# A change to a kernel

A Trainium2 kernel in raw Bass. Each change is traced through the code before it is run; then its result is given, and at the end why.

## The inputs

From the reference program:

~~~python
kernel_name = 'mk_hybrid_d2_jaxref_r8_736aa7'
~~~

The reference program's inputs, by name, type and shape:

~~~text
L0_attn_a_x: float32 [8, 256, 128]
L0_attn_a_W_q: float32 [64, 128]
L0_attn_a_W_k: float32 [64, 128]
L0_attn_a_W_v: float32 [1024, 128]
L0_attn_a_W_nudge: float32 [16, 4, 4]
L0_attn_a_chamber_bonus: float32 [16, 16]
L0_attn_a_W_out: float32 [128, 1024]
L0_attn_a_simple_roots: float32 [4, 4]
L0_attn_b_Wq: float32 [128, 1024]
L0_attn_b_Wk: float32 [128, 512]
L0_attn_b_Wv: float32 [128, 512]
L0_attn_b_Wo: float32 [1024, 128]
L0_ffn_W1: float32 [8, 128, 512]
L0_ffn_b1: float32 [8, 512]
L0_ffn_W2: float32 [8, 512, 128]
L0_ffn_b2: float32 [8, 128]
L0_ffn_Wr: float32 [128, 8]
L0_ffn_br: float32 [8]
L1_attn_a_b: float32 [256, 256]
L1_attn_a_Wqkv: float32 [128, 384]
L1_attn_a_bqkv: float32 [384]
L1_attn_a_Wout: float32 [128, 128]
L1_attn_a_bout: float32 [128]
L1_attn_b_ln_w: float32 [128]
L1_attn_b_ln_b: float32 [128]
L1_attn_b_Wq: float32 [128, 128]
L1_attn_b_Wk: float32 [128, 128]
L1_attn_b_Wv: float32 [128, 256]
L1_attn_b_conv_q: float32 [128, 4]
L1_attn_b_conv_k: float32 [128, 4]
L1_attn_b_conv_v: float32 [256, 4]
L1_attn_b_Wb: float32 [128, 4]
L1_attn_b_Wa: float32 [128, 4]
L1_attn_b_A_log: float32 [4]
L1_attn_b_dt_bias: float32 [4]
L1_attn_b_Wg: float32 [128, 256]
L1_attn_b_norm_w: float32 [64]
L1_attn_b_Wo: float32 [256, 128]
L1_ffn_w_gate: float32 [352, 128]
L1_ffn_w_up: float32 [352, 128]
L1_ffn_w_down: float32 [128, 352]
~~~

## The kernel

This version passes the check below. Parts that the changes do not touch are left out, as marked.

~~~python
from contextlib import ExitStack
import numpy as np
import concourse.bass as bass
from concourse import mybir
from concourse.alu_op_type import AluOpType as ALU
F32 = mybir.dt.float32
BF16 = mybir.dt.bfloat16
I32 = mybir.dt.int32
U32 = mybir.dt.uint32
ACT = mybir.ActivationFunctionType
AX = mybir.AxisListType.X
P = 128
D = 128
B, T = 8, 256
NT = B * T // P
TB = T // P
EPS = 1e-5
STAGES = list(range(8))
class Chain:
    def __init__(self, engine, semaphore):
        self.engine, self.semaphore, self.count = engine, semaphore, 0
    def __call__(self, instruction):
        self.count += 1
        instruction.then_inc(self.semaphore, 1)
        self.engine.wait_ge(self.semaphore, self.count)
class Scope:
    def __init__(self, nc, ctx, name):
        self.nc, self.ctx, self.name, self.sems = nc, ctx, name, []
    def sb(self, name, shape, dt=F32):
        return self.ctx.enter_context(self.nc.sbuf_tensor(f"{self.name}_{name}", shape, dt))
    def ps(self, name, shape, dt=F32):
        return self.ctx.enter_context(self.nc.psum_tensor(f"{self.name}_{name}", shape, dt))
    def sem(self, name):
        if not self.sems:
            self.ctx.callback(self.clear)
        self.sems.append(self.nc.alloc_semaphore(name=f"{self.name}_{name}"))
        return self.sems[-1]
# ... lines 38 to 43 stand in the diff
        made = s.sem("made")
        block = ctx.enter_context(nc.Block())
        @block.sync
        def _(sp):
            sp.dma_start(g.x[:], dram["x"].rearrange("(n p) d -> p n d", p=P)).then_inc(g.x_loaded, 16)
            for name, tile, src in g.loads:
                if name not in g.groups:
                    continue
                sp.dma_start(tile, src).then_inc(g.loaded[name], 16)
        @block.gpsimd
        def _(pool):
            nc.gpsimd.memset(g.ident[:], 0.0).then_inc(made, 1)
            nc.gpsimd.memset(g.ones[:], 1.0).then_inc(made, 1)
            nc.gpsimd.memset(g.neg_half[:], -0.5).then_inc(made, 1)
            pool.wait_ge(made, 3)
            nc.gpsimd.affine_select(out=g.ident[:], in_=g.ident[:], compare_op=ALU.not_equal, fill=1.0,
                                    base=0, pattern=[[-1, P]], channel_multiplier=1).then_inc(made, 1)
            nc.gpsimd.affine_select(out=g.strict[:], in_=g.ones[:], compare_op=ALU.is_gt, fill=0.0,
                                    base=0, pattern=[[1, P]], channel_multiplier=-1).then_inc(made, 1)
            nc.gpsimd.memset(g.mask_b[:], -1.0e30).then_inc(made, 1)
            pool.wait_ge(made, 6)
            nc.gpsimd.affine_select(out=g.mask_b[:], in_=g.mask_b[:], compare_op=ALU.is_gt, fill=0.0,
                                    base=0, pattern=[[1, P]], channel_multiplier=-1).then_inc(made, 1)
            nc.gpsimd.tensor_copy(g.ident_b[:], g.ident[:]).then_inc(made, 1)
            nc.gpsimd.iota(g.iota_i[:, 0:32], pattern=[[1, 32]], base=0, channel_multiplier=0).then_inc(made, 1)
            pool.wait_ge(made, 9)
        @block.vector
        def _(dve):
            dve.wait_ge(made, 9)
            nc.vector.tensor_copy(g.iota[:], g.iota_i[:, 0:32]).then_inc(made, 1)
def norm_block(nc, g, name, src, dst, dstT, gain=None, shift=None):
    GROUP = 4
    with ExitStack() as ctx:
# ... lines 77 to 82 left out
        chain, var_ready, rstd_ready, normed, turned, stored = map(
            s.sem, ("chain", "var_ready", "rstd_ready", "normed", "turned", "stored"))
        block = ctx.enter_context(nc.Block())
        @block.vector
        def _(dve):
            dve.wait_ge(g.x_loaded, 16)
            for n in range(NT):
                nc.vector.bn_stats(stats[:, n, :], src[:, n, :]).then_inc(chain, 1)
            dve.wait_ge(chain, NT)
            for n in range(NT):
                nc.vector.bn_aggr(moments[:, n, :], stats[:, n, :]).then_inc(chain, 1)
            dve.wait_ge(chain, 2 * NT)
            nc.vector.tensor_scalar(var_eps[:], moments[:, :, 1], EPS, None, ALU.add).then_inc(var_ready, 1)
            dve.wait_ge(rstd_ready, 1)
            for n in range(NT):
                nc.vector.tensor_scalar(dst[:, n, :], src[:, n, :], moments[:, n, 0:1], rstd[:, n:n + 1],
                                        ALU.subtract, ALU.mult).then_inc(normed, 1)
        @block.gpsimd
        def _(pool):
            pool.wait_ge(var_ready, 1)
            nc.gpsimd.tensor_tensor(rstd[:], var_eps[:], g.neg_half[:, 0:NT], ALU.pow).then_inc(rstd_ready, 1)
        if dstT is not None:
            @block.tensor
            def _(pe):
                for n in range(NT):
                    pe.wait_ge(normed, n + 1)
                    nc.tensor.transpose(tp[:, n // GROUP, n % GROUP * P:n % GROUP * P + P], dst[:, n, :],
                                        g.ident[:]).then_inc(turned, 1)
            @block.scalar
            def _(act):
                if gain is not None:
                    act.wait_ge(g.loaded["L1b"], 16 * g.n_loads["L1b"])
                for c in range(NT // GROUP):
                    act.wait_ge(turned, GROUP * (c + 1))
                    nc.scalar.activation(dstT[:, c * GROUP * P:(c + 1) * GROUP * P], tp[:, c, :], ACT.Identity,
                                         scale=1.0 if gain is None else gain,
                                         bias=0.0 if shift is None else shift).then_inc(stored, 1)
                act.wait_ge(stored, NT // GROUP)
E_, F_ = 8, 512
NS = NT + E_ - 1
FC = F_ // P
def route_block(nc, g, r):
    with ExitStack() as ctx:
# ... lines 126 to 152 left out
        chain, logits_ready, centred, exps_ready, onehot_ready, counts_ready = map(
            s.sem, ("chain", "logits_ready", "centred", "exps_ready", "onehot_ready", "counts_ready"))
        block = ctx.enter_context(nc.Block())
        @block.tensor
        def _(pe):
            pe.wait_ge(g.loaded["moe"], 16 * g.n_loads["moe"])
            for n in range(NT):
                ins = nc.tensor.matmul(lg[:, n, :], lhsT=g.xnT[:, n * P:(n + 1) * P], rhs=g.Wr[:],
                                       start=True, stop=True)
            ins.then_inc(logits_ready, 1)
            pe.wait_ge(onehot_ready, 1)
            nc.tensor.matmul(pre[:], lhsT=g.strict[:], rhs=oh[:], start=True, stop=True)
            nc.tensor.matmul(tot[:], lhsT=g.ones[:], rhs=oh[:], start=True, stop=True).then_inc(counts_ready, 1)
        @block.scalar
        def _(act):
            act.wait_ge(centred, 1)
            nc.scalar.activation(ex[:], first[:], ACT.Exp).then_inc(exps_ready, 1)
        @block.vector
        def _(dve):
# ... lines 172 to 179 left out
            nc.vector.tensor_tensor(first[:], L[:], mxb, ALU.subtract).then_inc(centred, 1)
# ... lines 181 to 210 left out
def experts_block(nc, g, r):
    with ExitStack() as ctx:
# ... lines 213 to 222 left out
        ps_t = s.ps("ps_t", [P, 2, F_])
        ps_y = s.ps("ps_y", [P, 2, F_])
        (scattered, sorted_in, x_turned, xT_ready, h_ready, hb_ready, gelu_ready, h_turned, hT_ready,
         y_ready, y_biased, y_out, gathered, zeroed) = map(s.sem, (
             "scattered", "sorted_in", "x_turned", "xT_ready", "h_ready", "hb_ready", "gelu_ready", "h_turned",
             "hT_ready", "y_ready", "y_biased", "y_out", "gathered", "zeroed"))
        block = ctx.enter_context(nc.Block())
        QUARTER = 6
        parts = [(a, min(a + QUARTER, NS)) for a in range(0, NS, QUARTER)]
        @block.gpsimd
        def _(pool):
            if r.tag == "0":
                nc.gpsimd.memset(xs[:], 0.0).then_inc(zeroed, 1)
                pool.wait_ge(zeroed, 1)
                pool.dma_start(g.sorted_x.rearrange("(n p) d -> p n d", p=P), xs[:]).then_inc(scattered, 16)
                pool.wait_ge(scattered, 16)
            z = 16 if r.tag == "0" else 0
            for n in range(NT):
                pool.indirect_dma_start(out=g.sorted_x, out_offset=bass.IndirectOffsetOnAxis(ap=r.slot[:, n:n + 1], axis=0),
                                        in_=g.xn[:, n, :], in_offset=None).then_inc(scattered, 16)
            pool.wait_ge(y_out, 16 * NS)
            for n in range(NT):
                pool.indirect_dma_start(out=yg[:, n, :], out_offset=None, in_=g.sorted_y,
                                        in_offset=bass.IndirectOffsetOnAxis(ap=r.slot[:, n:n + 1], axis=0)
                                        ).then_inc(gathered, 16)
        @block.sync
        def _(sp):
            z = 16 if r.tag == "0" else 0
            sp.wait_ge(scattered, 16 * NT + z)
            for k, (a, c) in enumerate(parts):
                sp.dma_start(xs[:, a:c, :], g.sorted_x.rearrange("(n p) d -> p n d", p=P)[:, a:c, :]).then_inc(sorted_in, 16)
            for j in range(NS):
                sp.wait_ge(y_biased, j + 1)
                sp.dma_start(g.sorted_y[j * P:(j + 1) * P, :], ys[:, j, :]).then_inc(y_out, 16)
        @block.tensor
        def _(pe):
            def up(j):
                pe.wait_ge(sorted_in, 16 * len(parts))
                if j >= 1:
                    pe.wait_ge(xT_ready, j)
                nc.tensor.transpose(ps_x[:, 0, 0:P], xs[:, j, :], g.ident[:]).then_inc(x_turned, 1)
# ... lines 264 to 292 left out
        def _(act):
            for j in range(NS):
                act.wait_ge(hb_ready, j + 1)
                if j >= 2:
                    act.wait_ge(h_turned, j - 1)
                nc.scalar.activation(h[:, j % 2, :], hb[:, j % 2, :], ACT.Gelu).then_inc(gelu_ready, 1)
                act.wait_ge(h_turned, j + 1)
                if j >= 2:
                    act.wait_ge(y_ready, j - 1)
                nc.scalar.activation(hT[:, j % 2, :, :].rearrange("p c k -> p (c k)"), ps_t[:, j % 2, :], ACT.Copy).then_inc(hT_ready, 1)
# ... lines 303 to 342 left out
H_, DH, DV = 16, 4, 64
GR = 4
HG = H_ // GR
def chamber_prepare_block(nc, g, a):
    HD = H_ * DH
    with ExitStack() as ctx:
# ... lines 349 to 355 stand in the diff
        lerp = s.sb("lerp", [P, NT * H_, 8])
        dif = s.sb("dif", [P, NT * H_, 4])
        bT = s.sb("bT", [P, T])
        mT = s.sb("mT", [P, T])
        pq = s.ps("pq", [P, 4, 512])
        pt = s.ps("pt", [P, 4, 512])
        (chain, qk_ready, squared, n2_ready, rn_ready, qkn_ready, turned, qkT_ready, nudged, sigmoid_ready,
         bonus_ready, bonus_turned, max_ready, max_turned, done) = map(s.sem, (
             "chain", "qk_ready", "squared", "n2_ready", "rn_ready", "qkn_ready", "turned", "qkT_ready", "nudged",
             "sigmoid_ready", "bonus_ready", "bonus_turned", "max_ready", "max_turned", "done"))
        block = ctx.enter_context(nc.Block())
        bank = lambda n: (n // 4, slice(n % 4 * P, n % 4 * P + P))
        pqv = pq[:].rearrange("p a (b c) -> p (a b) c", c=P)
        @block.tensor
        def _(pe):
# ... lines 371 to 376 left out
            for n in range(NT):
                c, sl = bank(n)
                nc.tensor.transpose(pt[:, c, sl], a.qk[:, n, :], g.ident[:]).then_inc(turned, 1)
# ... lines 380 to 385 left out
            for j in range(TB):
                ins = nc.tensor.transpose(pt[:, 0, j * P:(j + 1) * P],
                                          a.bonus[:, j].rearrange("p b h -> p (b h)"), g.ident[:])
            ins.then_inc(bonus_turned, 1)
            pe.wait_ge(max_ready, 1)
            for j in range(TB):
                ins = nc.tensor.transpose(pt[:, 1, j * P:(j + 1) * P], mT[:, j * P:(j + 1) * P], g.ident[:])
            ins.then_inc(max_turned, 1)
        @block.scalar
# ... lines 395 to 412 stand in the diff
            dve.wait_ge(g.loaded["L0a"], 16 * g.n_loads["L0a"])
            cb = g.cb[:].rearrange("p (h c) -> p h c", h=H_)
            link(nc.vector.tensor_tensor(cbd[:], cb[:, :, 8:16], cb[:, :, 0:8], ALU.subtract))
            dve.wait_ge(squared, 1)
# ... lines 417 to 422 stand in the diff
            dve.wait_ge(squared, 2)
# ... lines 424 to 429 stand in the diff
                                         pqv[:, :, 0:HD].rearrange("p n (h d) -> p n h d", d=DH),
                                         norm2[:, 0:NT * H_].rearrange("p (n h) -> p n h", n=NT).unsqueeze(3).to_broadcast([P, NT, H_, DH]),
                                         ALU.mult))
            sgv = sig[:].rearrange("p (n h) r -> p n h r", n=NT)
            lv = lerp[:].rearrange("p (n h) c -> p n h c", n=NT)
            for n in range(NT):
                nc.vector.tensor_tensor(lv[:, n], cbd[:], sgv[:, n, :, 3:4].to_broadcast([P, H_, 8]), ALU.mult).then_inc(chain, 1)
                link.count += 1
            dve.wait_ge(chain, link.count)
            for n in range(NT):
                nc.vector.tensor_tensor(lv[:, n], lv[:, n], cb[:, :, 0:8], ALU.add).then_inc(chain, 1)
                link.count += 1
            dve.wait_ge(chain, link.count)
            for rbit in (2, 1, 0):
                w = 1 << rbit
                link(nc.vector.tensor_tensor(dif[:, :, 0:w], lerp[:, :, w:2 * w], lerp[:, :, 0:w], ALU.subtract))
                link(nc.vector.tensor_tensor(dif[:, :, 0:w], dif[:, :, 0:w], sig[:, :, rbit:rbit + 1].to_broadcast([P, NT * H_, w]), ALU.mult))
                if rbit:
                    link(nc.vector.tensor_tensor(lerp[:, :, 0:w], lerp[:, :, 0:w], dif[:, :, 0:w], ALU.add))
            by_tile = lambda m: m[:, :, 0].rearrange("p (b j h) -> p b j h", b=B, j=TB)
            nc.vector.tensor_tensor(a.bonus[:].rearrange("p j b h -> p b j h"), by_tile(lerp), by_tile(dif), ALU.add).then_inc(bonus_ready, 1)
            dve.wait_ge(bonus_turned, 1)
            link(nc.vector.tensor_copy(bT[:], pt[:, 0, 0:T]))
            nc.vector.tensor_tensor_scan(mT[:], bT[:], bT[:], -3.0e38, ALU.max, ALU.max).then_inc(max_ready, 1)
# ... lines 454 to 465 stand in the diff
        o = s.sb("o", [P, 2, TB, H_ * DV])
        oT = s.sb("oT", [P, 8, T])
        ps_s = s.ps("ps_s", [P, SR, 512])
        o_banks = s.ps("ps_o", [P, 2, 512])
        ps_o = [o_banks[:, k, 0:TB * 2 * (DV + 1)].rearrange("p (j h v) -> p j h v", j=TB, h=2) for k in range(2)]
        ps_t = s.ps("ps_t", [P, 2, 512])
# ... lines 472 to 480 stand in the diff
        NV = TB * 2
        NO = TB * 2
        @block.gpsimd
        def _(pool):
# ... lines 485 to 501 stand in the diff
                for h in range(H_):
                    i = b * H_ + h
                    pool.wait_ge(expd, i + 1)
                    diag = pr[:, i % SR, :].rearrange("p (a c) -> p a c", c=P)[:, 0:3:2, :]
                    nc.gpsimd.affine_select(out=diag, in_=diag, compare_op=ALU.is_ge, fill=0.0, base=0,
                                            pattern=[[0, 2], [1, P]], channel_multiplier=-1).then_inc(masked, 1)
                if b + 2 < B:
                    widen(b + 2)
# ... lines 510 to 516 stand in the diff
                        if i % NW >= 2:
                            pe.wait_ge(w_stored, i - 1)
                        elif b >= 1:
                            pe.wait_ge(w_stored, NW * b)
# ... lines 521 to 528 stand in the diff
                        i = NV * b + 2 * j + c
                        if i:
                            pe.wait_ge(v_stored, i)
                        if b >= 2 and c == 0 and j == 0:
                            pe.wait_ge(added, TB * (b - 1))
# ... lines 534 to 536 left out
            def scores(b, h):
                i = b * H_ + h
                if h == 0:
                    pe.wait_ge(w_stored, NW * (b + 1))
                if i >= SR:
                    pe.wait_ge(expd, i - SR + 1)
                t, r = h // GR, slice(h % GR * 32, h % GR * 32 + 32)
                kT, qT = wideT[r, b % 2, 1, t, :], wideT[r, b % 2, 0, t, :]
                nc.tensor.matmul(ps_s[:, i % SR, 0:T], lhsT=kT[:, 0:P], rhs=qT[:, 0:T], start=True, stop=True)
                nc.tensor.matmul(ps_s[:, i % SR, T:T + P], lhsT=kT[:, P:T], rhs=qT[:, P:T], start=True, stop=True).then_inc(scored, 1)
            def values(b, h):
                i = b * H_ + h
                if h == 0:
                    pe.wait_ge(v_stored, NV * (b + 1))
                    pe.wait_ge(kept, 1)
                pe.wait_ge(masked, i + 1)
                k = i // 2
                if k >= 2 and h % 2 == 0:
                    pe.wait_ge(o_ready, k - 1)
# ... lines 556 to 560 left out
            def project(b):
                pe.wait_ge(o_ready, PAIRS * (b + 1))
                for j in range(TB):
                    for c in range(2):
                        i = NO * b + 2 * j + c
                        if i % 2 == 0:
                            pe.wait_ge(w_stored, NW * min(b + 2, B))
                        if i >= 2 and i % 4 >= 2:
                            pe.wait_ge(o_stored, i - 1)
                        for q in range(4):
                            ins = nc.tensor.transpose(ps_t[:, i % 2, q * P:(q + 1) * P],
                                                      o[:, b % 2, j, (4 * c + q) * P:(4 * c + q + 1) * P], g.ident[:])
                        ins.then_inc(o_turned, 1)
                for j in range(TB):
                    pe.wait_ge(o_stored, NO * b + 2 * j + 2)
                    pe.wait_ge(v_stored, NV * min(b + 2, B))
                    if b or j:
                        pe.wait_ge(added, TB * b + j)
# ... lines 579 to 581 left out
                    ins.then_inc(proj, 1)
            prepare(0)
            for b in range(B):
# ... lines 585 to 589 left out
                if b + 1 < B:
# ... lines 591 to 593 left out
        def _(act):
            def prepare(b):
                for i in range(NW * b, NW * b + NW):
                    act.wait_ge(w_turned, i + 1)
                    qk, j = divmod(i % NW, TB)
                    if b >= 2 and i % NW == 0:
                        act.wait_ge(scored, H_ * (b - 1))
                    nc.scalar.activation(wideT[:, b % 2, qk, :, j * P:(j + 1) * P], ps_t[:, i % 2, :].rearrange("p (t c) -> p t c", t=HG),
# ... lines 602 to 610 left out
            for b in range(B):
# ... lines 612 to 617 left out
                if b + 1 < B:
                    prepare(b + 1)
                for i in range(NO * b, NO * b + NO):
                    j, c = divmod(i % NO, 2)
                    act.wait_ge(o_turned, i + 1)
                    if b and i % NO == 0:
                        act.wait_ge(proj, TB * b)
                    nc.scalar.activation(oT[:, 4 * c:4 * c + 4, j * P:(j + 1) * P],
                                         ps_t[:, i % 2, :].rearrange("p (q c) -> p q c", q=4), ACT.Copy).then_inc(o_stored, 1)
# ... lines 627 to 633 stand in the diff
                    if b >= 2 and pair == 0:
                        dve.wait_ge(o_turned, NO * (b - 1))
                    link(nc.vector.reciprocal(rden[:, k % 2], ps_o[k % 2][:, :, :, DV]))
                    nc.vector.tensor_tensor(o[:, b % 2, :, pair * 2 * DV:(pair + 1) * 2 * DV].rearrange("p j (h v) -> p j h v", v=DV),
                                            ps_o[k % 2][:, :, :, 0:DV], rden[:, k % 2].unsqueeze(3).to_broadcast([P, TB, 2, DV]),
                                            ALU.mult).then_inc(o_ready, 1)
                for j in range(TB):
                    dve.wait_ge(proj, TB * b + j + 1)
                    n = b * TB + j
                    nc.vector.tensor_tensor(g.x[:, n, :], ps_v[:, 0:D], g.x[:, n, :], ALU.add).then_inc(added, 1)
def chamber_attention(nc, g):
    with ExitStack() as ctx:
        s = Scope(nc, ctx, "ch")
        norm_block(nc, g, "chln", g.x, g.xn, g.xnT)
        a = type("Chamber", (), {})()
# ... lines 649 to 654 stand in the diff
    with ExitStack() as ctx:
        s = Scope(nc, ctx, "at" + tag)
        NQK = heads + kv_heads
        BK = (NQK + 1) // 2
# ... lines 659 to 679 left out
        (qk_made, rotated, qk_ready, v_made, v_ready, scored, maxed, expd, inverted, scaled, p_turned,
         pT_ready, summed, oT_ready, proj, added, chain) = map(s.sem, (
             "qk_made", "rotated", "qk_ready", "v_made", "v_ready", "scored", "maxed", "expd", "inverted", "scaled",
             "p_turned", "pT_ready", "summed", "oT_ready", "proj", "added", "chain"))
        block = ctx.enter_context(nc.Block())
        N = B * heads
        ahead = lambda b: b + 1
        span = lambda j: slice(0, C0) if j == 0 else slice(C0, SW)
        @block.tensor
        def _(pe):
            pe.wait_ge(g.loaded[w.group], 16 * g.n_loads[w.group])
            def prepare(b):
                for c in range(BK):
# ... lines 693 to 695 left out
                    for u in range(2 * c, min(2 * c + 2, NQK)):
                        ins = nc.tensor.matmul(ps_q[:, u % 2 * T:(u % 2 + 1) * T], lhsT=w.qk[:, u * D:(u + 1) * D],
                                               rhs=g.xnT[:, b * T:(b + 1) * T], start=True, stop=True)
                    ins.then_inc(qk_made, 1)
                for j in range(TB):
# ... lines 701 to 703 left out
                    if b >= NBUF and j == 0:
                        pe.wait_ge(added, TB * (b - NBUF + 1))
                    nc.tensor.matmul(ps_v[:, 0:VW], lhsT=g.xnT[:, n * P:(n + 1) * P], rhs=w.v, start=True, stop=True).then_inc(v_made, 1)
            def scores(i):
# ... lines 708 to 713 left out
                for j in range(TB):
                    out = ps_s[:, i % 2, span(j)]
                    ins = nc.tensor.matmul(out, lhsT=qkT[:, b % NBUF, h, j * P:(j + 1) * P],
                                           rhs=qkT[:, b % NBUF, k, 0:out.shape[1]], start=True, stop=not causal)
                    if causal:
                        ins = nc.tensor.matmul(ps_s[:, i % 2, span(j).stop - P:span(j).stop], lhsT=g.ident_b[:], rhs=g.mask_b[:],
                                               start=False, stop=True)
                ins.then_inc(scored, 1)
            def turn(i):
# ... lines 723 to 725 left out
                for m, (j, k) in enumerate(blocks):
# ... lines 727 to 742 left out
            def project(b):
                pe.wait_ge(oT_ready, heads * (b + 1))
                pe.wait_ge(v_ready, TB * min(b + NBUF, B))
                for j in range(TB):
                    if b or j:
                        pe.wait_ge(added, TB * b + j)
# ... lines 749 to 751 left out
                    ins.then_inc(proj, 1)
# ... lines 753 to 804 left out
        def _(dve):
            dve.wait_ge(g.loaded[w.group], 16 * g.n_loads[w.group])
            link = Chain(dve, chain)
            def prepare(b):
                for c in range(BK):
# ... lines 810 to 812 left out
                    src = ps_q[:, 0:u * T].rearrange("p (u t) -> p u t", u=u)
                    if w.rope:
# ... lines 815 to 817 left out
                        half = P // 2
# ... lines 819 to 821 left out
                        nc.vector.tensor_tensor(dst[1][half:P], src[0:half], sin[0:half], ALU.mult).then_inc(rotated, 1)
# ... lines 823 to 839 left out
            for i in range(N + 3):
                if i < N:
# ... lines 842 to 852 left out
                    nc.vector.reciprocal(inv[:, i % 2, :], total[:, i % 2, :]).then_inc(inverted, 1)
                if 2 <= i < N + 2:
# ... lines 855 to 857 left out
                    if b >= 2 and h == 0:
                        dve.wait_ge(proj, TB * (b - 1))
                    nc.vector.tensor_copy(oT[:, b % 2, h, :], ps_o[:, k % 2, 0:T]).then_inc(oT_ready, 1)
                    if h == heads - 1:
                        for j in range(TB):
                            n = b * TB + j
                            dve.wait_ge(proj, n + 1)
                            if w.o_bias is not None:
                                link(nc.vector.tensor_tensor(g.x[:, n, :], g.x[:, n, :], w.o_bias, ALU.add))
                            nc.vector.tensor_tensor(g.x[:, n, :], ps_v[:, 0:D], g.x[:, n, :], ALU.add).then_inc(added, 1)
# ... lines 868 to 877 left out
    dve_link(nc.vector.tensor_reduce(amax, src, AX, ALU.max, apply_absolute_value=True))
# ... lines 879 to 881 left out
def quantise_round(dve_link, nc, src, inv, unit, magic):
    shape = list(src.shape)
# ... lines 884 to 888 left out
def ffn_weights_block(nc, g):
    W = 6 * P + IP
    with ExitStack() as ctx:
# ... lines 892 to 899 left out
        cleared, loaded, chain, quantised, turned = map(s.sem, ("cleared", "loaded", "chain", "quantised", "turned"))
        block = ctx.enter_context(nc.Block())
        LAST = I_ - 2 * P
        @block.gpsimd
        def _(pool):
            nc.gpsimd.memset(raw[:], 0.0).then_inc(cleared, 1)
        @block.sync
        def _(sp):
            sp.wait_ge(cleared, 1)
            for m, src in enumerate((g.dram["L1_ffn_w_gate"], g.dram["L1_ffn_w_up"])):
                dst = raw[:, m * 3 * P:(m + 1) * 3 * P].rearrange("p (c k) -> p c k", c=3)
                sp.dma_start(dst[:, 0:2, :], src[0:2 * P, :].rearrange("(c p) k -> p c k", p=P)).then_inc(loaded, 16)
                sp.dma_start(dst[0:LAST, 2, :], src[2 * P:I_, :]).then_inc(loaded, 16)
            sp.dma_start(raw[:, 6 * P:6 * P + I_], g.dram["L1_ffn_w_down"]).then_inc(loaded, 16)
        @block.vector
        def _(dve):
            link = Chain(dve, chain)
            dve.wait_ge(loaded, 5 * 16)
            b3 = lambda m: m[:].rearrange("p (b q) -> p b q", q=QB)
            quantise_scales(link, nc, b3(raw), amax[:], scale[:], inv[:])
            link(quantise_round(link, nc, b3(raw), inv[:], b3(unit), b3(magic)))
            nc.vector.tensor_tensor(b3(unit), b3(unit), scale[:].unsqueeze(2).to_broadcast([P, W // QB, QB]),
                                    ALU.mult).then_inc(quantised, 1)
        @block.tensor
        def _(pe):
            pe.wait_ge(quantised, 1)
            for m in range(3):
                for c in range(3):
                    ins = nc.tensor.transpose(tp[:, m, c * P:(c + 1) * P], unit[:, (3 * m + c) * P:(3 * m + c + 1) * P], g.ident[:])
                ins.then_inc(turned, 1)
        @block.scalar
        def _(act):
            act.wait_ge(turned, 3)
            for m in range(2):
                nc.scalar.activation(g.wguT[:, m * I_:(m + 1) * I_], tp[:, m, 0:I_], ACT.Copy)
            nc.scalar.activation(g.wdT[:].rearrange("p c n -> p (c n)"), tp[:, 2, 0:IP], ACT.Copy)
def ffn_block(nc, g, tag):
    with ExitStack() as ctx:
# ... lines 938 to 959 left out
        ps_t = s.ps("ps_t", [P, 2, 512])
        ps_y = s.ps("ps_y", [P, 512])
        (chain, xq_ready, x_turned, x_stored, gated, silu_ready, rounded, hq_ready, h_turned, h_stored, down, added,
         padded) = map(s.sem, ("chain", "xq_ready", "x_turned", "x_stored", "gated", "silu_ready", "rounded", "hq_ready",
                               "h_turned", "h_stored", "down", "added", "padded"))
        block = ctx.enter_context(nc.Block())
        hb = lambda m: m.rearrange("p (b q) -> p b q", q=QB)
        @block.gpsimd
        def _(pool):
            nc.gpsimd.memset(h[:], 0.0).then_inc(padded, 1)
            for n in range(NT):
                pool.wait_ge(rounded, n + 1)
                if n >= 2:
                    pool.wait_ge(h_turned, n - 1)
                nc.gpsimd.tensor_tensor(hb(hq[:, n % 2, :]), hb(hunit[:, n % 2, :]),
                                        hscale[:, n % 2, :].unsqueeze(2).to_broadcast([P, HB, QB]), ALU.mult).then_inc(hq_ready, 1)
        @block.tensor
        def _(pe):
            def up(n):
# ... lines 979 to 981 left out
                nc.tensor.transpose(ps_x[:, 0:P], unit[:, n, :], g.ident[:]).then_inc(x_turned, 1)
# ... lines 983 to 994 left out
            def project(n):
                pe.wait_ge(h_stored, n + 1)
                if n:
                    pe.wait_ge(added, n)
# ... lines 999 to 1008 left out
        def _(act):
# ... lines 1010 to 1015 left out
            for n in range(NT):
# ... lines 1017 to 1025 left out
                nc.scalar.activation(hqT[:, n % 2, :, :].rearrange("p c k -> p (c k)"), ps_t[:, n % 2, 0:IP], ACT.Copy).then_inc(h_stored, 1)
        @block.vector
        def _(dve):
# ... lines 1029 to 1038 left out
            for n in range(NT):
# ... lines 1040 to 1046 left out
                if n >= 1:
                    dve.wait_ge(down, n)
                    nc.vector.tensor_tensor(g.x[:, n - 1, :], ps_y[:, 0:D], g.x[:, n - 1, :], ALU.add).then_inc(added, 1)
            dve.wait_ge(down, NT)
            nc.vector.tensor_tensor(g.x[:, NT - 1, :], ps_y[:, 0:D], g.x[:, NT - 1, :], ALU.add).then_inc(added, 1)
# ... lines 1052 to 1054 left out
def delta_project_block(nc, g, d):
    with ExitStack() as ctx:
# ... lines 1057 to 1065 left out
        zeroed, chain, made, stored, convolved, turned, kept, gate_made, gate_kept = map(s.sem, (
            "zeroed", "chain", "made", "stored", "convolved", "turned", "kept", "gate_made", "gate_kept"))
        block = ctx.enter_context(nc.Block())
        @block.gpsimd
        def _(pool):
            nc.gpsimd.memset(padded[:], 0.0).then_inc(zeroed, 1)
        @block.tensor
        def _(pe):
            pe.wait_ge(g.loaded["L1b"], 16 * g.n_loads["L1b"])
            for m in range(STEPS + 1):
# ... lines 1076 to 1081 left out
                if m >= 1:
                    i = m - 1
                    pe.wait_ge(convolved, i + 1)
                    if i >= 2:
                        pe.wait_ge(kept, i - 1)
# ... lines 1087 to 1096 left out
        def _(act):
            act.wait_ge(zeroed, 1)
            for m in range(STEPS + 1):
# ... lines 1100 to 1105 left out
                if m >= 1:
# ... lines 1107 to 1109 left out
                    nc.scalar.activation(dst[:, k * GROUP:(k + 1) * GROUP, :],
                                         ps_b[:, (m - 1) % 2, :].rearrange("p (n c) -> p n c", n=GROUP), ACT.Silu).then_inc(kept, 1)
# ... lines 1112 to 1133 left out
def delta_decay_block(nc, g, d):
    with ExitStack() as ctx:
# ... lines 1136 to 1146 left out
        norm2 = s.sb("norm2", [P, 2, NT * DH_])
        rnorm = s.sb("rnorm", [P, 2, NT * DH_])
# ... lines 1149 to 1152 left out
        (chain, abs_ready, exp_ready, rate_ready, exponent_ready, decay_ready, squared, summed2, norm_ready, rn_ready, turned, pT_ready, p_turned,
         row_ready, row_out, beta_ready) = map(s.sem, (
             "chain", "abs_ready", "exp_ready", "rate_ready", "exponent_ready", "decay_ready", "squared", "summed2", "norm_ready", "rn_ready", "turned",
             "pT_ready", "p_turned", "row_ready", "row_out", "beta_ready"))
        block = ctx.enter_context(nc.Block())
        by_head = lambda m: m.rearrange("p n (h k) -> p (n h) k", k=HK_)
        @block.scalar
        def _(act):
            act.wait_ge(g.loaded["L1b"], 16 * g.n_loads["L1b"])
            nc.scalar.activation(rate[:], d.A_log[:], ACT.Exp).then_inc(rate_ready, 1)
            act.wait_ge(abs_ready, 1)
            nc.scalar.activation(u[:], az[:], ACT.Exp, scale=-1.0).then_inc(exp_ready, 1)
            for m, src in enumerate((d.q, d.k)):
                if m:
                    act.wait_ge(summed2, m)
                nc.scalar.activation(square[:], src[:], ACT.Square).then_inc(squared, 1)
            act.wait_ge(exponent_ready, 1)
            nc.scalar.activation(decay[:], poly[:], ACT.Exp, scale=-1.0).then_inc(decay_ready, 1)
            nc.scalar.activation(d.beta[:], d.logits[:, :, 0:DH_], ACT.Sigmoid).then_inc(beta_ready, 1)
        @block.gpsimd
        def _(pool):
            pool.wait_ge(norm_ready, 1)
            nc.gpsimd.tensor_tensor(rnorm[:], norm2[:], g.neg_half[:, 0:2 * NH].rearrange("p (a b) -> p a b", a=2), ALU.pow).then_inc(rn_ready, 1)
        @block.tensor
        def _(pe):
            pe.wait_ge(decay_ready, 1)
            nc.tensor.transpose(ps_a[0:NH, 0:P], decay[:].rearrange("p n h -> p (n h)"), g.ident[:]).then_inc(turned, 1)
            pe.wait_ge(pT_ready, 1)
            nc.tensor.transpose(ps_p[:, 0:NH], pT[:], g.ident[0:NH, 0:NH]).then_inc(p_turned, 1)
        @block.sync
        def _(sp):
            sp.wait_ge(row_ready, 1)
            sp.dma_start(g.decay_rows.rearrange("(a b) -> a b", b=P), aT[:]).then_inc(row_out, 16)
            sp.wait_ge(row_out, 16)
        @block.vector
        def _(dve):
# ... lines 1189 to 1205 left out
            nc.vector.tensor_tensor(poly[:], poly[:], rate[:].unsqueeze(1).to_broadcast([P, NT, DH_]), ALU.mult).then_inc(exponent_ready, 1)
            for m in range(2):
                dve.wait_ge(squared, m + 1)
                nc.vector.tensor_reduce(norm2[:, m, :], by_head(square[:]), AX, ALU.add).then_inc(summed2, 1)
            dve.wait_ge(summed2, 2)
            nc.vector.tensor_scalar(norm2[:], norm2[:], 1e-6, None, ALU.add).then_inc(norm_ready, 1)
            dve.wait_ge(rn_ready, 1)
# ... lines 1213 to 1227 left out
def delta_rule_block(nc, g, d):
    LEVELS = 7
    SEQS = NT // 2
    with ExitStack() as ctx:
        s = Scope(nc, ctx, "dlr")
        W = DH_ * P
        half = P // 2
# ... lines 1235 to 1248 left out
        S = s.sb("S", [P, DH_, HV_])
        ps_t = s.ps("ps_t", [P, 512])
# ... lines 1251 to 1255 left out
        (zeroed, chain, turned, t3_ready, sel_ready, products, lt_ready, masked, mt0_ready, m0_turned, m0_ready, x_made, x_ready,
         gain_made, gain_added, kd_ready, u_made, u_ready, s_made, s_ready, kq_made, rhs_ready, o_made, o_ready,
         q_read, scanned) = map(s.sem, (
# ... lines 1259 to 1261 left out
        spread_in = [s.sem(f"spread_in{k}") for k in range(4)]
        block = ctx.enter_context(nc.Block())
        flat = lambda m: m.rearrange("p h t -> p (h t)")
        M = lambda q, c: inverse[:, q % 2, c, 0:W].rearrange("p (h t) -> p h t", h=DH_)
        MT = lambda q, c: inverse[:, q % 2, c, W:2 * W].rearrange("p (h t) -> p h t", h=DH_)
# ... lines 1267 to 1275 left out
        def _(sp):
            for n in range(NT):
                if n >= 4:
                    sp.wait_ge(scanned, n - 3)
                rows = g.decay_rows[n * W:(n + 1) * W].rearrange("(o a) -> o a", o=1)
                sp.dma_start(spread[:, n % 4, :], rows.broadcast_to([P, W])).then_inc(spread_in[n % 4], 16)
        @block.gpsimd
        def _(pool):
            nc.gpsimd.memset(LTm[:], 0.0).then_inc(zeroed, 1)
            nc.gpsimd.memset(X[:], 0.0).then_inc(zeroed, 1)
            pool.wait_ge(g.loaded["L1b"], 16 * g.n_loads["L1b"])
            pool.wait_ge(zeroed, 2)
            for n in range(NT):
                p, c = divmod(n, 2)
                pool.wait_ge(lt_ready, 2 * n + 1)
                for lvl in range(LEVELS):
# ... lines 1292 to 1296 left out
                    nc.gpsimd.tensor_tensor(halves4(LTm[:, c, lvl], lvl, 1), halves4(LT[:, c], lvl, 1),
                                            mask.to_broadcast([P, DH_, half >> lvl, 1 << lvl]), ALU.mult).then_inc(masked, 1)
        @block.tensor
        def _(pe):
# ... lines 1301 to 1360 left out
            def output(r, c):
# ... lines 1362 to 1365 left out
                elif r:
                    pe.wait_ge(o_ready, n)
# ... lines 1368 to 1375 left out
            def read_state(r):
                pe.wait_ge(s_ready, r + 1)
                pe.wait_ge(o_ready, 2 * r + 1)
# ... lines 1379 to 1415 left out
        def _(act):
            def keep_turned(n):
# ... lines 1418 to 1421 left out
                nc.scalar.activation(T3[:, p % 2, c].rearrange("p a t -> p (a t)"), ps_t[:, 0:3 * P], ACT.Copy).then_inc(t3_ready, 1)
# ... lines 1423 to 1455 left out
        def _(dve):
# ... lines 1457 to 1495 left out
            def add_gain(q, lvl, c):
# ... lines 1497 to 1502 left out
                else:
                    last = halves4(MT(q, c), lvl, 1)
# ... lines 1505 to 1547 left out
def delta_output_block(nc, g, d):
    G4 = 4
    with ExitStack() as ctx:
# ... lines 1551 to 1555 left out
        ps_t = s.ps("ps_t", [P, 2, 512])
        ps_y = s.ps("ps_y", [P, 2, 512])
        (chain, squared, reduced, mean_ready, inv_ready, gated, turned, stored, made, added) = map(s.sem, (
            "chain", "squared", "reduced", "mean_ready", "inv_ready", "gated", "turned", "stored", "made", "added"))
        block = ctx.enter_context(nc.Block())
        NG = NT // G4
        @block.scalar
        def _(act):
            for k in range(NG):
                if k:
                    act.wait_ge(reduced, k)
                nc.scalar.activation(square[:], d.o[:, k * G4:(k + 1) * G4, :], ACT.Square).then_inc(squared, 1)
            for n in range(NT):
                act.wait_ge(turned, n + 1)
                if n >= 2:
                    act.wait_ge(made, n - 1)
                nc.scalar.activation(oT[:, n % 2, :], ps_t[:, n % 2, 0:2 * P], ACT.Copy).then_inc(stored, 1)
        @block.gpsimd
        def _(pool):
            pool.wait_ge(mean_ready, 1)
            nc.gpsimd.tensor_tensor(inv[:], mean[:], g.neg_half[:, 0:NT * DH_].rearrange("p (n h) -> p n h", h=DH_), ALU.pow).then_inc(inv_ready, 1)
# ... lines 1577 to 1642 left out
        block = ctx.enter_context(nc.Block())
        @block.sync
        def _(sp):
            sp.dma_start(out.rearrange("(n p) d -> p n d", p=P), g.x[:]).then_inc(g.stored, 16)
            sp.wait_ge(g.stored, 16)
def build(nc, dram, out):
    with ExitStack() as ctx:
# ... lines 1650 to 1654 left out
        g.ident = s.sb("ident", [P, P])
        g.ones = s.sb("ones", [P, P])
        g.strict = s.sb("strict", [P, P])
        g.neg_half = s.sb("neg_half", [P, 512])
# ... lines 1659 to 1661 left out
        g.stored = nc.alloc_semaphore(name="stored")
# ... lines 1663 to 1665 left out
        for group in ("moe", "L0a", "L0b", "L1a", "L1b"):
            g.loaded[group], g.n_loads[group] = nc.alloc_semaphore(name="loaded_" + group), 0
# ... lines 1668 to 1671 left out
        g.ident_b = s.sb("ident_b", [P, P], BF16)
# ... lines 1673 to 1675 left out
        w1.qk, w1.v = w1_qkv, w1_qkv[:, 2 * D:3 * D]
# ... lines 1677 to 1704 left out
        g.decay_rows = nc.dram_tensor("decay_rows", (NT * DH_ * P,), F32, kind="Internal").ap()
# ... lines 1706 to 1708 left out
        g.groups = {group for st in STAGES for group in stage_groups[st]}
# ... lines 1710 to 1738 left out
        w0.qk = s.sb("w0_qk", [P, (QK + KV) * D])
# ... lines 1740 to 1822 left out
~~~

## The check

Each version is built for the chip and then run in the instruction-level simulator with its race detector on. The run must end, and the outputs must be finite and agree with the reference within bounds. A version can fail by a data race, a semaphore race, a deadlock, NaN or inf, wrong values, a read of memory that it has not written, or a refusal by the build. The simulator fills memory that was never written with NaN and refuses most reads of bytes that still belong to an earlier tile.

## Change 1, to the kernel above

~~~diff
--- before.py
+++ after.py
@@ -38,6 +38,17 @@
     def clear(self):
         self.nc.clear_and_free_semaphores(self.sems)
         self.nc.all_engine_barrier()
+def rsqrt_refined(link, nc, r, root, x, tmp, last=None):
+    link(nc.vector.reciprocal(r, root))
+    link(nc.vector.tensor_tensor(tmp, r, r, ALU.mult))
+    link(nc.vector.scalar_tensor_tensor(tmp, tmp, -0.5, x, ALU.mult, ALU.mult))
+    link(nc.vector.scalar_tensor_tensor(r, tmp, 1.5, r, ALU.add, ALU.mult))
+def split(link, nc, src, parts, rest):
+    link(nc.vector.tensor_copy(parts[0], src))
+    link(nc.vector.tensor_tensor(rest, src, parts[0], ALU.subtract))
+    link(nc.vector.tensor_copy(parts[1], rest))
+    link(nc.vector.tensor_tensor(rest, rest, parts[1], ALU.subtract))
+    link(nc.vector.tensor_copy(parts[2], rest))
 def load_block(nc, g, dram):
     with ExitStack() as ctx:
         s = Scope(nc, ctx, "load")
@@ -349,7 +360,9 @@
         s = Scope(nc, ctx, "chp")
         square = s.sb("square", [P, NT, 2 * HD])
         norm2 = s.sb("norm2", [P, NT * 2 * H_])
+        root = s.sb("root", [P, NT * 2 * H_])
         rnorm = s.sb("rnorm", [P, NT * 2 * H_])
+        newton = s.sb("newton", [P, NT * 2 * H_])
         qkT = s.sb("qkT", [P, NT, P])
         sig = s.sb("sig", [P, NT * H_, DH])
         cbd = s.sb("cbd", [P, H_, 8])
@@ -395,18 +408,16 @@
         def _(act):
             act.wait_ge(qk_ready, 1)
             nc.scalar.activation(square[:].rearrange("p n c -> p (n c)"), pq[:].rearrange("p a b -> p (a b)"), ACT.Square).then_inc(squared, 1)
+            act.wait_ge(n2_ready, 1)
+            nc.scalar.activation(root[:], norm2[:], ACT.Sqrt).then_inc(rn_ready, 1)
             for c in range(4):
                 act.wait_ge(turned, 4 * (c + 1))
                 nc.scalar.activation(qkT[:, 4 * c:4 * c + 4, :].rearrange("p n c -> p (n c)"), pt[:, c, :], ACT.Copy).then_inc(qkT_ready, 1)
             act.wait_ge(nudged, 1)
             nc.scalar.activation(square[:, :, 0:HD], pqv[:, :, 0:HD], ACT.Square).then_inc(squared, 1)
             nc.scalar.activation(sig[:].rearrange("p (n h) r -> p n (h r)", n=NT), pqv[:, :, HD:2 * HD], ACT.Sigmoid, scale=3.0).then_inc(sigmoid_ready, 1)
-        @block.gpsimd
-        def _(pool):
-            pool.wait_ge(n2_ready, 1)
-            nc.gpsimd.tensor_tensor(rnorm[:], norm2[:], g.neg_half[:], ALU.pow).then_inc(rn_ready, 1)
-            pool.wait_ge(n2_ready, 2)
-            nc.gpsimd.tensor_tensor(rnorm[:, 0:NT * H_], norm2[:, 0:NT * H_], g.neg_half[:, 0:NT * H_], ALU.pow).then_inc(rn_ready, 1)
+            act.wait_ge(n2_ready, 2)
+            nc.scalar.activation(root[:, 0:NT * H_], norm2[:, 0:NT * H_], ACT.Sqrt).then_inc(rn_ready, 1)
         @block.vector
         def _(dve):
             link = Chain(dve, chain)
@@ -417,6 +428,7 @@
             link(nc.vector.tensor_reduce(norm2[:], square[:].rearrange("p n (h d) -> p (n h) d", d=DH), AX, ALU.add))
             nc.vector.tensor_scalar(norm2[:], norm2[:], 1e-24, None, ALU.max).then_inc(n2_ready, 1)
             dve.wait_ge(rn_ready, 1)
+            rsqrt_refined(link, nc, rnorm[:], root[:], norm2[:], newton[:])
             nc.vector.tensor_tensor(a.qk[:].rearrange("p n (h d) -> p (n h) d", d=DH),
                                     pq[:].rearrange("p a (b d) -> p (a b) d", d=DH),
                                     rnorm[:].unsqueeze(2).to_broadcast([P, NT * 2 * H_, DH]), ALU.mult).then_inc(qkn_ready, 1)
@@ -424,6 +436,8 @@
             link(nc.vector.tensor_reduce(norm2[:, 0:NT * H_], square[:, :, 0:HD].rearrange("p n (h d) -> p n h d", d=DH), AX, ALU.add))
             nc.vector.tensor_scalar(norm2[:, 0:NT * H_], norm2[:, 0:NT * H_], 1e-24, None, ALU.max).then_inc(n2_ready, 1)
             dve.wait_ge(rn_ready, 2)
+            half = slice(0, NT * H_)
+            rsqrt_refined(link, nc, rnorm[:, half], root[:, half], norm2[:, half], newton[:, half])
             dve.wait_ge(sigmoid_ready, 1)
             link(nc.vector.tensor_scalar(norm2[:, 0:NT * H_], rnorm[:, 0:NT * H_], float(DH) ** -0.5, None, ALU.mult))
             link(nc.vector.tensor_tensor(a.qk[:, :, 0:HD].rearrange("p n (h d) -> p n h d", d=DH),
@@ -454,12 +468,19 @@
             dve.wait_ge(max_turned, 1)
             nc.vector.tensor_scalar(a.negmax[:].rearrange("p (b j) h -> p j b h", j=TB),
                                     pt[:, 1, 0:T].rearrange("p (j b h) -> p j b h", j=TB, b=B), -1.0, None, ALU.mult).then_inc(done, 1)
+            dve.wait_ge(done, 1)
+            for src, parts in ((a.bonus[:].rearrange("p j b h -> p (j b h)"), a.bonus3), (a.negmax[:].rearrange("p n h -> p (n h)"), a.negmax3)):
+                split(link, nc, src, [parts[:, k, :] for k in range(3)], newton[:, half])
 def chamber_attention_block(nc, g, a):
+    Q_HIGH, Q_MID, Q_LOW = slice(0, 3), slice(3, 6, 2), slice(4, 5)
+    K_LOW, K_MID, K_HIGH = slice(0, 1), slice(1, 6, 4), slice(2, 5)
+    BONUS, MAXIMUM = slice(6 * DH, 6 * DH + 3), slice(6 * DH + 3, 6 * DH + 6)
     with ExitStack() as ctx:
         s = Scope(nc, ctx, "cha")
         SR = 3
-        wide = s.sb("wide", [P, 2, 2, TB, H_, 32])
-        wideT = s.sb("wideT", [P, 2, 2, HG, T])
+        wide = s.sb("wide", [P, 2, 2, TB, H_, 32], BF16)
+        wideT = s.sb("wideT", [P, 2, 2, HG, T], BF16)
+        rest = s.sb("rest", [P, TB, 2 * H_ * DH])
         V = s.sb("V", [P, 2, TB, H_, DV + 1])
         pr = s.sb("pr", [P, SR, T + P])
         rden = s.sb("rden", [P, 2, TB, 2])
@@ -472,9 +493,9 @@
         ps_v = s.ps("ps_v", [P, 512])
         PAIRS = H_ // 2
         (zeroed, widened, w_turned, w_stored, v_ready, v_stored, scored, expd, masked, summed, o_ready,
-         o_turned, o_stored, proj, added, chain, kept) = map(s.sem, (
+         o_turned, o_stored, proj, added, chain, kept, split_ready) = map(s.sem, (
              "zeroed", "widened", "w_turned", "w_stored", "v_ready", "v_stored", "scored", "expd", "masked", "summed",
-             "o_ready", "o_turned", "o_stored", "proj", "added", "chain", "kept"))
+             "o_ready", "o_turned", "o_stored", "proj", "added", "chain", "kept", "split_ready"))
         block = ctx.enter_context(nc.Block())
         HD = H_ * DH
         NW = 4
@@ -485,17 +506,16 @@
             nc.gpsimd.memset(wide[:], 0.0).then_inc(zeroed, 1)
             nc.gpsimd.memset(V[:, :, :, :, DV:DV + 1], 1.0).then_inc(kept, 1)
             pool.wait_ge(zeroed, 1)
-            nc.gpsimd.memset(wide[:, :, 0, :, :, DH:DH + 1], 1.0).then_inc(zeroed, 1)
-            nc.gpsimd.memset(wide[:, :, 1, :, :, DH + 1:DH + 2], 1.0).then_inc(zeroed, 1)
+            nc.gpsimd.memset(wide[:, :, 0, :, :, BONUS], 1.0).then_inc(zeroed, 1)
+            nc.gpsimd.memset(wide[:, :, 1, :, :, MAXIMUM], 1.0).then_inc(zeroed, 1)
             pool.wait_ge(zeroed, 3)
             def widen(b):
                 if b >= 2:
                     pool.wait_ge(w_turned, NW * (b - 1))
-                t = slice(b * TB, b * TB + TB)
-                nc.gpsimd.tensor_copy(wide[:, b % 2, 0, :, :, 0:DH], a.qk[:, t, 0:HD].rearrange("p n (h d) -> p n h d", d=DH)).then_inc(widened, 1)
-                nc.gpsimd.tensor_copy(wide[:, b % 2, 1, :, :, 0:DH], a.qk[:, t, HD:2 * HD].rearrange("p n (h d) -> p n h d", d=DH)).then_inc(widened, 1)
-                nc.gpsimd.tensor_copy(wide[:, b % 2, 0, :, :, DH + 1], a.negmax[:, t, :]).then_inc(widened, 1)
-                nc.gpsimd.tensor_copy(wide[:, b % 2, 1, :, :, DH], a.bonus[:, :, b, :]).then_inc(widened, 1)
+                bonus = a.bonus3[:].rearrange("p k (j b h) -> p j h k b", j=TB, b=B)
+                negmax = a.negmax3[:].rearrange("p k (b j h) -> p j h k b", j=TB, b=B)
+                nc.gpsimd.tensor_copy(wide[:, b % 2, 0, :, :, MAXIMUM], negmax[:, :, :, :, b]).then_inc(widened, 1)
+                nc.gpsimd.tensor_copy(wide[:, b % 2, 1, :, :, BONUS], bonus[:, :, :, :, b]).then_inc(widened, 1)
             widen(0)
             widen(1)
             for b in range(B):
@@ -510,7 +530,8 @@
         @block.tensor
         def _(pe):
             def prepare(b):
-                pe.wait_ge(widened, 4 * (b + 1))
+                pe.wait_ge(widened, 2 * (b + 1))
+                pe.wait_ge(split_ready, b + 1)
                 for qk in range(2):
                     for j in range(TB):
                         i = NW * b + qk * TB + j
@@ -521,8 +542,9 @@
                             if b >= 2:
                                 pe.wait_ge(o_stored, NO * (b - 1))
                         for t in range(HG):
-                            ins = nc.tensor.transpose(ps_t[:, i % 2, t * P:(t + 1) * P],
-                                                      wide[:, b % 2, qk, j, t * GR:(t + 1) * GR, :].rearrange("p h c -> p (h c)"), g.ident[:])
+                            ins = nc.tensor.matmul(ps_t[:, i % 2, t * P:(t + 1) * P],
+                                                   lhsT=wide[:, b % 2, qk, j, t * GR:(t + 1) * GR, :].rearrange("p h c -> p (h c)"),
+                                                   rhs=g.ident_b[:], start=True, stop=True)
                         ins.then_inc(w_turned, 1)
                 for j in range(TB):
                     for c in range(2):
@@ -627,7 +649,31 @@
         @block.vector
         def _(dve):
             link = Chain(dve, chain)
+            def split_qk(b):
+                if b >= 2:
+                    dve.wait_ge(w_turned, NW * (b - 1))
+                t = slice(b * TB, b * TB + TB)
+                rows = lambda qk, groups: wide[:, b % 2, qk, :, :, 0:6 * DH].rearrange("p j h (g d) -> p j h g d", d=DH)[:, :, :, groups, :]
+                source = lambda m, qk: m[:, :, qk * HD:(qk + 1) * HD].rearrange("p j (h d) -> p j h d", d=DH)
+                src = a.qk[:, t, :]
+                for q_groups, k_groups in ((Q_HIGH, K_HIGH), (Q_MID, K_MID), (Q_LOW, K_LOW)):
+                    for j in range(TB):
+                        for qk, groups in enumerate((q_groups, k_groups)):
+                            to = rows(qk, groups)[:, j]
+                            frm = source(src, qk)[:, j].unsqueeze(2).to_broadcast([P, H_, to.shape[2], DH])
+                            link(nc.vector.tensor_copy(to, frm))
+                    if q_groups is not Q_LOW:
+                        for qk, groups in enumerate((q_groups, k_groups)):
+                            link(nc.vector.tensor_tensor(source(rest[:], qk), source(src, qk), rows(qk, groups)[:, :, :, 0, :], ALU.subtract))
+                        src = rest[:]
+                dve.wait_ge(chain, link.count)
+                nc.vector.memset(rden[0:1, 0, 0, 0:1], 0.0).then_inc(split_ready, 1)
+            dve.wait_ge(zeroed, 3)
+            split_qk(0)
+            split_qk(1)
             for b in range(B):
+                if b and b + 1 < B:
+                    split_qk(b + 1)
                 for pair in range(PAIRS):
                     k = b * PAIRS + pair
                     dve.wait_ge(summed, 2 * (k + 1))
@@ -649,6 +695,8 @@
         a.qk = g.xn
         a.bonus = s.sb("bonus", [P, TB, B, H_])
         a.negmax = s.sb("negmax", [P, NT, H_])
+        a.bonus3 = s.sb("bonus3", [P, 3, NT * H_], BF16)
+        a.negmax3 = s.sb("negmax3", [P, 3, NT * H_], BF16)
         chamber_prepare_block(nc, g, a)
         chamber_attention_block(nc, g, a)
 def attention_block(nc, g, tag, heads, kv_heads, causal, w):
~~~

### Trace

1. The diff, in order.
 - `rsqrt_refined` and `split` are new DVE helpers in which every operation goes through `link`.
 - The prepare block gains `root` and `newton`, each [128, 512] fp32.
 - The two Pool `pow` calls become ACT `Sqrt` calls, with the same `n2_ready` and `rn_ready`.
 - DVE runs one Newton step after each `rn_ready` wait.
 - After `done`, DVE splits `a.bonus` and `a.negmax` into `bonus3` and `negmax3`, using `newton[:, half]`.
 - `wide` and `wideT` become bf16, and `rest` is new.
 - Semaphore `split_ready` is new. Pool's `widen` drops from four increments to two.
 - PE `prepare` waits on both counts and replaces the transpose with a matmul against `g.ident_b`.
 - DVE gains `split_qk`, which ends in a memset into `rden`.
 - `bonus3` and `negmax3` are allocated as [128, 3, 256] bf16.

2. Does moving the root to ACT create a wait cycle? ACT writes `square` (`squared` 1), then waits for `n2_ready` 1. DVE needs only `squared` 1 for that, and then waits for `rn_ready` 1, which the Sqrt supplies. Later ACT emits `squared` 2 and the sigmoid, and waits for `n2_ready` 2. DVE reaches that increment after `squared` 2 and waits for `rn_ready` 2 before it waits for `sigmoid_ready`. No cycle. The removed Pool block carried no other wait.

3. Newton arithmetic. r = 1/root; tmp = r²; tmp = -0.5·r²·x; r = (tmp + 1.5)·r. That is the right step. At the floor x = 1e-24, root is 1e-12 and r² is 1e24, which fits fp32, and -0.5·1e24·1e-24 is -0.5. No infinity appears. All operands are SBUF fp32 of equal shape, [128, 512] first and [128, 256] second.

4. Reuse of `root`, `norm2` and `rnorm`. The second Sqrt rewrites `root[:, 0:256]` after `n2_ready` 2. DVE's read of the old root was linked and finished long before. DVE's second change of `norm2` follows `rn_ready` 1, so ACT has read it. The old `rnorm` is read by the operation carrying `qkn_ready`. The PE and ACT lines between it and `squared` 2 are partly left out, but ACT's `turned` and `nudged` waits stand before that second square.

5. The bonus split. `dve.wait_ge(done, 1)` covers `a.negmax`. `a.bonus` was written with `bonus_ready`, and DVE later waits for `bonus_turned`, which comes after PE's transposes of that buffer. Inside `split` each result is linked before the next read. `newton[:, half]` is 256 wide, equal to both sources. The fp32 remainder minus bf16 parts gives high, middle and low.

6. Layouts read by `widen`. `bonus` flattens as (j b h), since the tile is [P, TB, B, H]; `negmax` as (b j h), since n = 2b + j. Both views after `[..., b]` are [128, 2, 16, 3], equal to `wide[..., MAXIMUM]` and `wide[..., BONUS]`. Constants of 1.0 sit in q columns 24:27 and k columns 27:30; data goes into k 24:27 and q 27:30. The dot product adds bonus and negmax once each. Columns 30 and 31 stay zero.

7. The q/k groups of four columns. q holds high in 0,1,2, middle in 3,5, low in 4. k holds low in 0, middle in 1,5, high in 2,3,4. The products are HL, HM, HH, MH, LH, MM, with nothing doubled, and the dropped terms are tiny. `slice(1, 6, 4)` must give two entries; the existing `0:3:2` already yields two, so a stepped slice rounds up. `to` is [128, 16, G, 4] and `frm` broadcasts to that. Subtractions use [128, 2, 16, 4] on all sides. Group index 0 is 0 then 3 for q, and 2 then 1 for k: the right parts.

8. Is bf16 legal in the PE path? `lhsT` is 128 bf16 columns of `wide`, `rhs` is bf16 identity, and the output is an fp32 128-column piece of a bank. `lhsT.T @ I` is the transpose. Four `start=True` matmuls fall in one bank. The Trainium skill's PSUM page says such a flag clears bits and not data, and nothing accumulates across these four disjoint pieces. `wideT` in bf16 feeds both score operands, so dtypes match.

9. Who writes `wide`, and when? DVE waits for `zeroed` 3 before `split_qk(0)`, so the Pool memsets are complete. DVE then writes columns 0:24, Pool 24:30: disjoint. For b = 2, both writers wait for `w_turned` ≥ 4, the end of batch 0 on slot 0. For b = 7, both wait for 24, six batches turned, which covers batch 5 on slot 1. PE waits for `widened` 2(b+1) and `split_ready` b+1: 2 and 1 first, 16 and 8 last.

10. Do the `split_ready` counts arrive? Two calls come before the loop, then b = 1..6 give batches 2..7, eight in all. At DVE's b = 1 the wait for `w_turned` 4 is already met. At b = 2 it needs 8, from `prepare(1)`. `project(0)` waits for `w_stored` 8, and DVE has passed `proj` of batch 0. At b = 6, `split_qk(7)` needs 24, already supplied the same way. No deadlock.

11. The token memset on `rden[0:1, 0, 0, 0:1]`. Could it overtake a reader? For b ≥ 1 DVE has waited for `proj` of the previous batch, and `project` waits for `o_ready` 8b, so all reads of `rden` are complete. The first two memsets have linked operations between them.

12. Is the memset ordered with the next `reciprocal` into `rden[:, 0]`? Between them stands `dve.wait_ge(summed, ...)`, and batch 0's values need only `split_ready` 1, so the second memset is not covered by semaphores. It is a write after a write on one engine. The PSUM page calls VectorE's queue strict FIFO, and the VectorE page describes the pipe emptying before the next operation, while warning that this is no read-after-write fence. No reader uses the zero: the reciprocal overwrites it and is itself linked before its reader. The value is safe; whether the detector objects to this pair is not shown.

13. Space. `wide` and `wideT` each fall from 16384 to 8192 bytes, and `rest` adds 1024. The prepare block adds 4096 plus 3072 for the parts. The full total cannot be formed.

14. Weighing. Waits, shapes and algebra close. The riskiest new access is the `rden` memset before the first reciprocal, closed only by in-order writes on DVE, with `dve.wait_ge(summed, 2 * (k + 1))` between. If anything fails, a data race there is the likeliest form. The forecast is a pass, with that pair as the open risk.

Verdict before the run: it passes the check (chance of passing: 69 in 100).

### Result

The version failed with a data race.

~~~text
RaceCondition: Single-core race (core 0)
WRITE(cha_rden) without proper synchronization with prior op WRITE(cha_rden) which is DVE instruction #154, but this WRITE is only synchronized with DVE instructions through #153.
Prior Instruction I-3033 : DVE Memset wait:S[cha_chain]>=32 out=[dt.float32@cha_rden_set:[[8, 1], [1, 1]]] mode=Const constant=0  update:S[cha_split_ready]++1
Current Instruction I-3035 : DVE Reciprocal wait:S[cha_summed]>=2 out=[dt.float32@cha_rden_set:[[8, 128], [1, 4]]] in=[dt.float32@cha_ps_o_set+64:[[1024, 128], [65, 4]]]  update:S[cha_chain]++1
~~~

## Trying a fix

Step 12 found this pair. Memset I-3033, DVE #154, increments `cha_split_ready`; Reciprocal I-3035 rewrites `rden` after `cha_summed` >= 2 and is synchronized only through #153. The repair makes DVE observe the memset's own completion, since `link` does not count it.

~~~diff
--- before.py
+++ after.py
@@ -669,4 +669,5 @@
                 dve.wait_ge(chain, link.count)
                 nc.vector.memset(rden[0:1, 0, 0, 0:1], 0.0).then_inc(split_ready, 1)
+                dve.wait_ge(split_ready, b + 1)
             dve.wait_ge(zeroed, 3)
             split_qk(0)
~~~

Calls run for batches 0 to 7 in order, so the wait for `b + 1` is met by the memset just issued, adds no cycle and orders it before every later DVE instruction. It also orders successive `split_ready` increments. No buffer or semaphore is added. The remaining risk is a second fault later in the attention block, such as one in the split writes to `wide` or in values, which the stop at the first reciprocal would have hidden. Chance of passing: 86 in 100.

The patched version passed the check.

The run confirms that waiting on the memset's own increment removes the race, and that no second fault was hidden behind it. The patched version was not run on a chip. The patch cures the fault. DVE now waits for each memset. After `split_qk(0)` that wait is more than needed, because the linked copies that follow already order that memset before the reciprocal. Whether PE's order would already cover the memsets of the calls inside the loop rests on lines 585 to 593, which are left out.

## Why change 1 failed

The rule comes from the message: two writes to the same bytes need proper synchronization even when both are on DVE. Before the change, `rden[:, k % 2]` had one kind of writer, the linked `reciprocal`, so the wait in `Chain.__call__` ordered each write before whatever DVE did next.

Chip harm is unclear. A late zero would corrupt one reciprocal. The Trainium skill's VectorE page measures same-engine read-after-write as unsafe and says an instruction that is not held starts earlier. That measurement is of a read after a write, not of two writes.

The trace in hindsight. Step 12 found the exact pair and the right count, "batch 0's values need only `split_ready` 1", and then called the value safe on in-order writes on DVE, leaving open whether the detector objects. It assumed that FIFO issue and pipe emptying order two writes. The VectorE page limits that: an instruction that is not held starts earlier. Step 14 leaned on `dve.wait_ge(summed, 2 * (k + 1))` standing between, although step 12 had shown that this wait does not cover the second memset.

The code gave a warning. `Chain.__call__` puts a wait after every linked DVE instruction, and in `split_qk` the memset alone bypassed it, incrementing a semaphore that DVE did not wait on.

Step 11 asked whether earlier readers of `rden` were finished and left the next writer to step 12. Its remark that the first two memsets have linked operations between them holds, and the chain wait on the second memset covers the first. Step 14 ranked the right risk but still forecast a pass. The recounted sizes in step 13 and the `w_turned` values 4, 8 and 24 hold.

To carry over, for a dummy on DVE: when a dummy instruction is added only to carry a semaphore increment, check its written bytes against the next instruction on the same engine that writes them, and require between them an explicit drain or a wait that covers the dummy, by its own increment or by that of a later compute instruction on the same engine; queue order did not satisfy this checker.
